# A change to a kernel

A Trainium2 kernel in raw Bass. Each change is traced through the code before it is run; then its result is given, and at the end why.

## The inputs

The reference program's inputs, by name, type and shape:

~~~text
x: float32 [6250, 256]
src: int32 [100000]
dst: int32 [100000]
edge_attr_8: float32 [100000, 8]
edge_type_8: int32 [100000]
L0_gnn_Wq: float32 [256, 256]
L0_gnn_Wk: float32 [256, 256]
L0_gnn_Wv: float32 [256, 256]
L0_gnn_Wo: float32 [256, 256]
L0_ffn_W1: float32 [256, 1024]
L0_ffn_b1: float32 [1024]
L0_ffn_Wg: float32 [1024, 8]
L0_ffn_bg: float32 [8]
L0_ffn_Wd: float32 [8, 1024, 256]
L0_ffn_bd: float32 [8, 256]
L1_gnn_W: float32 [8, 256, 256]
L1_gnn_attn_src: float32 [8, 32]
L1_gnn_attn_dst: float32 [8, 32]
L1_ffn_router_w: float32 [8, 256]
L1_ffn_w1: float32 [8, 256, 256]
L1_ffn_b1: float32 [8, 256]
L1_ffn_w2: float32 [8, 256, 256]
L1_ffn_b2: float32 [8, 256]
~~~

## The kernel

This version passes the check below. Parts that the changes do not touch are left out, as marked.

~~~python
from contextlib import ExitStack
import concourse.bass as bass
from concourse import mybir
ALU = mybir.AluOpType
ACT = mybir.ActivationFunctionType
AX = mybir.AxisListType
F32 = mybir.dt.float32
BF16 = mybir.dt.bfloat16
I32 = mybir.dt.int32
U32 = mybir.dt.uint32
P = 128
N, FEAT, HEADS = 6250, 256, 8
DH = FEAT // HEADS
E = 100000
RELS = 8
EXPERTS = 8
# ... lines 17 to 23 left out
IT = 16
CHUNKS = 16
STEPS = -(-(TILES + LAST_BLOCK) // IT) * IT
ITS = STEPS // IT
SPAD = STEPS + IT
CS = SPAD // CHUNKS
SGROUPS = -(-SPAD // P)
CLEN = CS * P
assert CS * CHUNKS == SPAD
# ... lines 33 to 36 left out
assert BLOCKS <= PACK and PACK ** 4 <= 2 ** 24
QSCALE = float(DH) ** 0.5
LN_EPS = 1e-5
NUMC = FEAT + HEADS
# ... lines 41 to 89 left out
def merge_path(nc, m, d):
    with ExitStack() as ctx:
# ... lines 92 to 112 left out
        pend = ctx.enter_context(nc.psum_tensor("path_pend", [P, 2, 512], F32))
        pjt = ctx.enter_context(nc.psum_tensor("path_pjt", [SGROUPS, P], F32))
# ... lines 115 to 193 left out
        pt = [ctx2.enter_context(nc.psum_tensor(f"turn_p{i}", [P, 512], F32)) for i in range(4)]
# ... lines 195 to 206 left out
        def _(dve):
# ... lines 208 to 214 left out
            link(dve.scalar_tensor_tensor(srcf[:, 0:SPAD], srcf[:, 0:SPAD], float(RELS), typf[:, 0:SPAD], ALU.mult, ALU.add))
            dve.tensor_copy(m.idx_rel[:, :], srcf[:, 0:SPAD])
            link(dve.scalar_tensor_tensor(m.dst_in[:, :], jb[:, :], -float(P), dstf[:, 0:SPAD], ALU.mult, ALU.add))
            link(dve.tensor_scalar(m.outside[:, :], m.dst_in[:, :], -0.5, -BIG, ALU.is_lt, ALU.mult))
            link(dve.tensor_scalar(dstf[:, 0:SPAD], m.dst_in[:, :], P - 0.5, -BIG, ALU.is_gt, ALU.mult))
            link(dve.tensor_tensor(m.outside[:, :], m.outside[:, :], dstf[:, 0:SPAD], ALU.add))
            tm = m.relmask[:, :].rearrange("p (s r) -> p s r", r=RELS)
            for r in range(RELS):
# ... lines 223 to 259 left out
def edge_bias(nc, m, d, S):
    with ExitStack() as ctx:
        s = sems(nc, m, "bias", "pool load link tsel g0 g1 tp tc")
        rows = ctx.enter_context(nc.sbuf_tensor("bias_rows", [P, 2, P * HEADS], F32))
        pt = [ctx.enter_context(nc.psum_tensor(f"bias_p{i}", [P, 4, P], F32)) for i in range(4)]
        Sv = by_head(S)
        n_groups = 2 * SGROUPS
        with nc.Block() as block:
# ... lines 268 to 276 left out
            def _(dve):
                for g in range(n_groups):
# ... lines 279 to 281 left out
                    dve.tensor_tensor(Sv[:, 4 * hh:4 * hh + 4, k * P:k * P + cols], pt[g % 4][:, :, 0:cols],
                                      m.outside[:, k * P:k * P + cols].unsqueeze(1).to_broadcast([P, 4, cols]),
# ... lines 284 to 296 left out
def shared(nc, ctx, m):
# ... lines 298 to 313 left out
    m.outside = sb("outside", [P, SPAD], F32)
    m.relmask = sb("relmask", [P, SPAD * RELS], BF16)
# ... lines 316 to 319 left out
def scores_attention(nc, m, d, S):
    PAIRS = IT // 2
    with ExitStack() as ctx:
        s = sems(nc, m, "dot", "staged pair_used masks turned turned_sb q_rows summed added")
# ... lines 324 to 327 left out
        OH = sb("OH", [P, IT, P], BF16)
        OHT = sb("OHT", [P, IT, P], F32)
        prod = sb("prod", [P, 2, 2 * FEAT], F32)
        ST = sb("ST", [P, IT * HEADS], F32)
        TP = [ctx.enter_context(nc.psum_tensor(f"dot_TP{i}", [P, 1024], BF16)) for i in range(2)]
        QP = [ctx.enter_context(nc.psum_tensor(f"dot_QP{i}", [P, 2 * FEAT], F32)) for i in range(4)]
        with nc.Block() as block:
            @block.gpsimd
            def _(pool):
                with pool.Fori(0, ITS) as it:
                    for u in range(IT):
                        if u % 8 == 0:
                            pool.wait_ge(s["staged"], it * 2 + (u // 8 + 1))
                        if u % 2 == 0:
                            pool.wait_ge(s["pair_used"], it * PAIRS + (u // 2 + 1))
# ... lines 343 to 348 left out
            def _(act):
                def to_sbuf(quad, slot):
                    act.wait_ge(s["turned"], quad + 1)
                    act.copy(OHT[:, 4 * slot:4 * slot + 4, :].rearrange("p a b -> p (a b)"),
                             TP[slot % 2][:, 0:512]).then_inc(s["turned_sb"], 1)
# ... lines 354 to 357 left out
                with act.Fori(0, ITS) as it:
                    for q in range(4):
                        act.wait_ge(s["q_rows"], it * PAIRS + (2 * q + 2))
# ... lines 361 to 365 left out
            def _(pe):
                def turn(quad, slot):
                    pe.wait_ge(s["masks"], quad + 1)
                    for i in range(4):
                        mm = pe.transpose(TP[slot % 2][:, i * P:(i + 1) * P], OH[:, 4 * slot + i, :], m.ident_b[:, :])
                    mm.then_inc(s["turned"], 1)
                for q in range(4):
                    if q >= 2:
                        pe.wait_ge(s["turned_sb"], q - 1)
                    turn(q, q)
                with pe.Fori(0, ITS) as it:
                    for q in range(4):
                        pe.wait_ge(s["turned_sb"], it * 4 + (q + 1))
                        for v in (2 * q, 2 * q + 1):
                            pe.wait_ge(s["pair_used"], it * PAIRS + (v + 1))
                            for i in range(2):
                                u = 2 * v + i
                                blk = pe.value_load(m.jrow[0:1, bass.ds(it * IT + u, 1)], min_val=0, max_val=LAST_BLOCK)
                                mm = pe.matmul(QP[v % 4][:, i * FEAT:(i + 1) * FEAT], OHT[:, u, :],
                                               m.node[:, bass.ds(blk * FEAT, FEAT)], start=True, stop=True)
                            mm.then_inc(s["q_rows"], 1)
                        pe.wait_ge(s["turned_sb"], it * 4 + (3 + q))
                        turn(it * 4 + (4 + q), q)
            @block.vector
            def _(dve):
                def make_masks(step, slot):
                    for i in range(4):
                        ins = dve.tensor_scalar(OH[:, slot + i, :], m.iota_f[:, :], m.dst_in[:, bass.ds(step + i, 1)],
# ... lines 394 to 399 left out
                dve.sem_inc(s["added"], 1)
                with dve.Fori(0, ITS) as it:
                    def sum_heads(v):
                        dve.wait_ge(s["pair_used"], it * PAIRS + (v + 5))
                        if v == 0:
                            dve.wait_ge(s["added"], it + 1)
                        dve.tensor_reduce(ST[:, v * 16:(v + 1) * 16], prod[:, v % 2, :].rearrange("p (a b) -> p a b", b=DH),
                                          AX.X, ALU.add).then_inc(s["summed"], 1)
                    for v in range(PAIRS):
# ... lines 409 to 411 left out
                        dve.wait_ge(s["q_rows"], it * PAIRS + (v + 1))
                        dve.wait_ge(s["summed"], it * PAIRS + (v + 1))
# ... lines 414 to 416 left out
                        dve.tensor_tensor(prod[:, v % 2, :], K[:, at:at + 2, :].rearrange("p a b -> p (a b)"),
                                          QP[v % 4][:, :], ALU.mult).then_inc(s["pair_used"], 1)
                        if v >= 1:
                            sum_heads(v - 1)
                    sum_heads(PAIRS - 1)
                    Sit = by_head(S)[:, :, bass.ds(it * IT, IT)]
                    dve.wait_ge(s["summed"], it * PAIRS + (PAIRS + 2))
                    dve.tensor_tensor(Sit, Sit, ST[:, :].rearrange("p (s h) -> p h s", h=HEADS), ALU.add).then_inc(s["added"], 1)
def segment_softmax(nc, m, S, floor, name):
    with ExitStack() as ctx:
# ... lines 427 to 432 left out
        pt = [ctx.enter_context(nc.psum_tensor(f"{name}_p{i}", [P, 512], F32)) for i in range(4)]
        pr = ctx.enter_context(nc.psum_tensor(f"{name}_pr", [1, P], F32))
        pc = ctx.enter_context(nc.psum_tensor(f"{name}_pc", [P, 1], F32))
        Sv = S[:, :].rearrange("p (hc g) -> p g hc", g=CS)
        QUADS = -(-CS // 4)
        quad = lambda q: range(4 * q, min(4 * q + 4, CS))
        cuts = [0, 14, 27, 40, CS]
        with nc.Block() as block:
            @block.tensor
            def _(pe):
                for q in range(QUADS):
# ... lines 444 to 454 left out
                for q in range(QUADS):
# ... lines 456 to 462 left out
            def _(act):
                for q in range(QUADS):
# ... lines 465 to 472 left out
            def _(dve):
# ... lines 474 to 479 left out
                dve.wait_ge(s["copied"], QUADS)
# ... lines 481 to 506 left out
                for q in range(QUADS):
# ... lines 508 to 511 left out
def aggregate(nc, m, S, table, idx, name):
    LEAD = 4
    PAIRS = IT // 2
    with ExitStack() as ctx:
        s = sems(nc, m, name, "staged masks weighted weights cleared sums added")
        v_in = [new_sem(nc, m, f"{name}_v_in{i}") for i in range(IT)]
        sb = lambda nm, sh, dt: ctx.enter_context(nc.sbuf_tensor(f"{name}_{nm}", sh, dt))
        V = sb("V", [P, IT, FEAT], F32)
        stage = sb("stage", [P, IT], I32)
        OH = sb("OH", [P, IT, P], F32)
        U = sb("U", [P, IT, NUMC], F32)
        AP_ = [ctx.enter_context(nc.psum_tensor(f"{name}_AP{i}", [P, 512], F32)) for i in range(2)]
        SP = [ctx.enter_context(nc.psum_tensor(f"{name}_SP{i}", [P, 512], F32)) for i in range(4)]
        with nc.Block() as block:
            @block.gpsimd
            def _(pool):
                def gather(u, new_half, half, pair):
# ... lines 529 to 534 left out
                    pool.indirect_dma_start(out=V[:, u, :], out_offset=None, in_=table[:, :],
                                            in_offset=bass.IndirectOffsetOnAxis(ap=stage[:, u:u + 1], axis=0)
                                            ).then_inc(v_in[u], 16)
                for u in range(LEAD):
                    gather(u, u == 0, 1, u // 2 + 1)
                with pool.Fori(0, ITS) as it:
                    for a in range(LEAD, LEAD + IT):
                        gather(a % IT, a % 8 == 0, it * 2 + (a // 8 + 1), it * PAIRS + (a // 2 + 1))
            @block.scalar
            def _(act):
                def weights(half, h):
                    w = by_head(S)[:, :, bass.ds(half * 8, 8)].rearrange("p h s -> p s h")
                    act.copy(AP_[h][:, 0:8 * HEADS].rearrange("p (s h) -> p s h", h=HEADS), w).then_inc(s["weights"], 1)
                    act.copy(U[:, 8 * h:8 * h + 8, FEAT:NUMC], w).then_inc(s["weights"], 1)
# ... lines 549 to 564 left out
            def _(pe):
                def sum_step(u, masks, weighted, half, free):
# ... lines 567 to 571 left out
                    pe.wait_ge(s["added"], free)
                    pe.matmul(SP[u % 4][:, 0:NUMC], OH[:, u, :], U[:, u, :], start=True, stop=True).then_inc(s["sums"], 1)
                for u in range(LEAD):
                    sum_step(u, u + 1, u // 2 + (PAIRS + 1), 1, u + 1)
                with pe.Fori(0, ITS) as it:
                    for a in range(LEAD, LEAD + IT):
                        sum_step(a % IT, it * IT + (a + 1), it * PAIRS + (a // 2 + PAIRS + 1), it * 2 + (a // 8 + 1),
                                 it * IT + (a + 1))
            @block.vector
            def _(dve):
                def make_mask(step, slot):
                    dve.tensor_scalar(OH[:, slot, :], m.iota_f[:, :], m.dst_in[:, bass.ds(step, 1)], None,
                                      ALU.is_equal).then_inc(s["masks"], 1)
                def weigh(v, rows_in, half):
                    if v % 4 == 0:
                        dve.wait_ge(s["weights"], half * 2)
                    for u in (2 * v, 2 * v + 1):
                        dve.wait_ge(v_in[u], rows_in)
                    at = 2 * v
                    dve.tensor_tensor(U[:, at:at + 2, 0:FEAT].rearrange("p s (a b) -> p s a b", b=DH),
                                      V[:, at:at + 2, :].rearrange("p s (a b) -> p s a b", b=DH),
                                      AP_[(v // 4) % 2][:, (v % 4) * 16:(v % 4 + 1) * 16].rearrange(
                                          "p (s a) -> p s a", a=HEADS).unsqueeze(3).to_broadcast([P, 2, HEADS, DH]),
                                      ALU.mult).then_inc(s["weighted"], 1)
                dve.memset(m.node[:, :], 0.0).then_inc(s["cleared"], 1)
                dve.wait_ge(s["cleared"], 1)
                dve.sem_inc(s["weighted"], PAIRS)
                dve.sem_inc(s["added"], 4)
                for u in range(2 * LEAD):
                    make_mask(u, u)
                for v in range(2):
                    weigh(v, 16, 1)
                with dve.Fori(0, ITS) as it:
                    _, packed = nc.values_load_multi_w_load_instructions(
                        m.jquad[0:1, bass.ds(it * (IT // 4), IT // 4)], engines=[mybir.EngineType.DVE],
                        min_val=0, max_val=PACK ** 4 - 1)
                    for q in range(4):
                        for i in range(4):
                            u = 4 * q + i
                            if i % 2 == 0:
                                v = u // 2 + LEAD // 2
                                weigh(v % PAIRS, it * 16 + 16 * (v // PAIRS + 1), it * 2 + (v // 4 + 1))
                            dve.wait_ge(s["sums"], it * IT + (u + 1))
                            dve.wait_ge(s["added"], it * IT + (u + 4))
                            blk = nc.s_assert_within((packed[q] >> (6 * i)) & (PACK - 1), 0, LAST_BLOCK,
                                                     skip_runtime_bounds_check_because="each is a step's block number")
                            acc = m.node[:, bass.ds(blk * NUMC, NUMC)]
                            dve.tensor_tensor(acc, acc, SP[u % 4][:, 0:NUMC], ALU.add).then_inc(s["added"], 1)
                            if i % 2 == 0:
                                for n in (u + 2 * LEAD, u + 2 * LEAD + 1):
# ... lines 622 to 632 left out
def has(t, count):
    return not isinstance(t, int) or 0 <= t < count
def need(eng, sem, value):
    if not isinstance(value, int) or value > 0:
        eng.wait_ge(sem, value)
# ... lines 638 to 651 left out
def norm_front(nc, m, ctx, name, tiles, banks=2):
# ... lines 653 to 660 left out
    T = [ctx.enter_context(nc.psum_tensor(f"{name}_T{i}", [P, 512], F32)) for i in range(banks)]
    f.T = [T[i * (banks - 1)][:, (2 - banks) * i * FEAT:(2 - banks) * i * FEAT + FEAT] for i in range(2)]
# ... lines 663 to 678 left out
def front_turn(pe, m, f, t, i):
    if has(t, f.tiles):
        pe.wait_ge(f.s["normed"], t + 1)
        need(pe, f.s["yT"], t + 1 - f.banks)
        for k in range(2):
            mm = pe.transpose(f.T[i][:, k * P:(k + 1) * P], f.Y[:, i, k * P:(k + 1) * P], m.ident[:, :])
        mm.then_inc(f.s["turned"], 1)
def front_copy(eng, copy, f, t, i, used, per=1):
    if has(t, f.tiles):
        eng.wait_ge(f.s["turned"], t + 1)
        need(eng, used, (t - 1) * per)
        copy(f.YT[:, i, :], f.T[i][:, 0:FEAT]).then_inc(f.s["yT"], 1)
def project_attention(nc, m, d):
    with ExitStack() as ctx:
# ... lines 693 to 697 left out
        W = sb("W", [P, 2, 3 * FEAT], F32)
        X = sb("X", [P, 2, FEAT], F32)
        KV = sb("KV", [P, 2, 2 * FEAT], F32)
        Q = [ctx.enter_context(nc.psum_tensor(f"qkv_Q{i}", [P, 512], F32)) for i in range(2)]
        KVP = [ctx.enter_context(nc.psum_tensor(f"qkv_KV{i}", [P, 512], F32)) for i in range(2)]
        LEAD = 5
        with nc.Block() as block:
            @block.sync
            def _(sp):
                for k in range(2):
                    sp.dma_start(W[:, k, :], d["wqkv"][k * P:(k + 1) * P, :]).then_inc(s["w"], 16)
# ... lines 709 to 723 left out
                pipeline(sp, body, LEAD, 1, BLOCKS)
            @block.gpsimd
            def _(pool):
                pipeline(pool, lambda t, i: front_scale(pool, m, f, t + 4, i), LEAD, 1, BLOCKS)
            @block.scalar
            def _(act):
# ... lines 730 to 735 left out
                pipeline(act, body, LEAD, 1, BLOCKS)
            @block.vector
            def _(dve):
# ... lines 739 to 747 left out
                pipeline(dve, body, LEAD, 1, BLOCKS)
            @block.tensor
            def _(pe):
                pe.wait_ge(s["w"], 32)
                def body(t, i):
                    if has(t, BLOCKS):
# ... lines 754 to 756 left out
                        for k in range(2):
                            pe.matmul(Q[i][:, 0:FEAT], f.YT[:, i, k * P:(k + 1) * P], W[:, k, 0:FEAT],
                                      start=(k == 0), stop=(k == 1))
                        for k in range(2):
                            mm = pe.matmul(KVP[i][:, :], f.YT[:, i, k * P:(k + 1) * P], W[:, k, FEAT:],
# ... lines 762 to 764 left out
                pipeline(pe, body, LEAD, 1, BLOCKS)
# ... lines 766 to 778 left out
def attend_and_route(nc, m, d):
    KC = HID // P
    with ExitStack() as ctx:
# ... lines 782 to 798 left out
        TO = ctx.enter_context(nc.psum_tensor("gate_TO", [P, 512], F32))
        OUT = ctx.enter_context(nc.psum_tensor("gate_OUT", [P, 512], F32))
        LG = ctx.enter_context(nc.psum_tensor("gate_LG", [P, 512], F32))
        HB = [ctx.enter_context(nc.psum_tensor(f"gate_HB{i}", [P, 512], F32)) for i in range(2)]
        LOADS = 7
        LEAD = 6
        node = lambda t, a, b: m.node[:, bass.ds(t * NUMC + a, b - a)]
        with nc.Block() as block:
            @block.sync
            def _(sp):
# ... lines 809 to 833 left out
                pipeline(sp, body, LEAD, 1, BLOCKS)
                sp.wait_ge(s["filled"], 16 * 8)
            @block.gpsimd
            def _(pool):
                pool.memset(zeros[:, :], 0.0).then_inc(s["zeroed"], 1)
                pipeline(pool, lambda t, i: front_scale(pool, m, f, t + 4, i), LEAD, 1, BLOCKS)
            @block.scalar
            def _(act):
# ... lines 842 to 850 left out
                pipeline(act, body, LEAD, 1, BLOCKS)
            @block.tensor
            def _(pe):
# ... lines 854 to 881 left out
                pipeline(pe, body, LEAD, 1, BLOCKS)
            @block.vector
            def _(dve):
                dve.wait_ge(s["w"], 16 * LOADS)
                def body(t, i):
# ... lines 887 to 909 left out
                    if has(n, BLOCKS):
                        dve.tensor_scalar(r[:, i, :], node(n, FEAT, NUMC), 1e-30, None, ALU.max).then_inc(s["clipped"], 1)
# ... lines 912 to 919 left out
                pipeline(dve, body, LEAD, 1, BLOCKS)
# ... lines 921 to 931 left out
def sort_by_expert(nc, m, d):
    BE = BLOCKS * EXPERTS
    with ExitStack() as ctx:
# ... lines 935 to 948 left out
        before = sb("before", [P, P], F32)
# ... lines 950 to 956 left out
        WITHIN = ctx.enter_context(nc.psum_tensor("sort_within", [P, 512], F32))
        TOTAL = ctx.enter_context(nc.psum_tensor("sort_total", [P, 512], F32))
# ... lines 959 to 1021 left out
def scatter_rows(nc, m, d):
    SLOTS = 5
    ROUNDS = BLOCKS // SLOTS
    assert ROUNDS * SLOTS == BLOCKS
# ... lines 1026 to 1067 left out
def expert_of_sorted(nc, m, d):
    KC = HID // P
    with ExitStack() as ctx:
# ... lines 1071 to 1082 left out
        T = [ctx.enter_context(nc.psum_tensor(f"exp_T{i}", [P, 512], F32)) for i in range(2)]
        HB = [ctx.enter_context(nc.psum_tensor(f"exp_HB{i}", [P, 512], F32)) for i in range(2)]
        RB = [ctx.enter_context(nc.psum_tensor(f"exp_RB{i}", [P, 512], F32)) for i in range(2)]
        LOADS = 4 + KC
        LEAD = 4
        with nc.Block() as block:
            @block.sync
            def _(sp):
# ... lines 1091 to 1111 left out
                pipeline(sp, body, LEAD, 2, SORTED)
            @block.scalar
            def _(act):
# ... lines 1115 to 1123 left out
                pipeline(act, body, LEAD, 2, SORTED)
            @block.tensor
            def _(pe):
                pe.wait_ge(s["w"], 16 * LOADS)
                def body(t, i):
# ... lines 1129 to 1142 left out
                    if has(n, SORTED):
                        slot_wait(pe, y_in[i], n, 16)
                        need(pe, s["yT"], n - 1)
                        for k in range(2):
                            mm = pe.transpose(T[i][:, k * P:(k + 1) * P], Y[:, i, k * P:(k + 1) * P], m.ident[:, :])
                        mm.then_inc(s["turned"], 1)
                pipeline(pe, body, LEAD, 2, SORTED)
            @block.vector
            def _(dve):
                def body(t, i):
# ... lines 1153 to 1158 left out
                    if has(n, SORTED):
                        dve.wait_ge(s["turned"], n + 1)
                        need(dve, s["hidden"], (n - 1) * 2)
                        dve.tensor_copy(YT[:, i, :], T[i][:, 0:FEAT]).then_inc(s["yT"], 1)
                pipeline(dve, body, LEAD, 2, SORTED)
def project_relations(nc, m, d):
    RH = RELS * HEADS
    COLS = RELS * FEAT + 2 * RH
    with ExitStack() as ctx:
# ... lines 1168 to 1175 left out
        WN = sb("WN", [P, 2, RELS * FEAT], F32)
# ... lines 1177 to 1180 left out
        H = sb("H", [P, 2, RELS * NUMC], F32)
        HP = [ctx.enter_context(nc.psum_tensor(f"pr_H{i}", [P, 512], F32)) for i in range(4)]
        SP_ = [ctx.enter_context(nc.psum_tensor(f"pr_S{i}", [P, 512], F32)) for i in range(2)]
        fold = lambda h, r: SP_[h][:, r * 2 * HEADS:(r + 1) * 2 * HEADS]
        h_rows = d["h_tab"].rearrange("(n r) c -> n (r c)", r=RELS)
        by_rel = lambda i: H[:, i, :].rearrange("p (r c) -> p r c", c=NUMC)
        node = lambda t: m.node[:, bass.ds(t * NUMC, FEAT)]
        LEAD = 7
        with nc.Block() as block:
            @block.sync
            def _(sp):
                for k in range(2):
                    sp.dma_start(WX[:, k, 0:RELS * FEAT], d["wr_t"][k * P:(k + 1) * P, :]).then_inc(s["w"], 16)
# ... lines 1194 to 1213 left out
                pipeline(sp, body, LEAD, 1, BLOCKS)
            @block.gpsimd
            def _(pool):
# ... lines 1217 to 1226 left out
                pipeline(pool, body, LEAD, 1, BLOCKS)
            @block.scalar
            def _(act):
# ... lines 1230 to 1237 left out
                pipeline(act, body, LEAD, 1, BLOCKS)
            @block.vector
            def _(dve):
# ... lines 1241 to 1247 left out
                for h in range(2):
                    for j in range(2):
                        at = RELS * FEAT + j * RH
                        dve.tensor_copy(WX[:, h, at:at + RH].rearrange("p (r h) -> p r h", h=HEADS),
                                        SP_[h][:, 0:2 * RH].rearrange("p (r h) -> p r h", h=2 * HEADS)[
                                            :, :, j * HEADS:(j + 1) * HEADS]).then_inc(s["folded"], 1)
                def body(t, i):
# ... lines 1255 to 1271 left out
                    if has(t, BLOCKS):
                        dve.wait_ge(s["sc_mm"], t + 1)
                        need(dve, s["rows_free"], t - 1)
                        dve.tensor_copy(by_rel(i)[:, :, FEAT:NUMC],
                                        SP_[i][:, 0:RH].rearrange("p (r h) -> p r h", h=HEADS)).then_inc(s["sc_out"], 1)
                        dve.tensor_copy(m.sd[:, bass.ds(t * RH, RH)].rearrange("p (h r) -> p h r", r=RELS),
                                        SP_[i][:, RH:2 * RH].rearrange("p (r h) -> p h r", h=HEADS)).then_inc(s["d_out"], 1)
                pipeline(dve, body, LEAD, 1, BLOCKS)
            @block.tensor
            def _(pe):
                pe.wait_ge(s["w"], 64)
                pe.wait_ge(s["link"], 4)
                for h in range(2):
                    for r in range(RELS):
# ... lines 1286 to 1290 left out
                def body(t, i):
                    if has(t, BLOCKS):
# ... lines 1293 to 1295 left out
                        for k in range(2):
                            mm = pe.matmul(SP_[i][:, 0:2 * RH], f.YT[:, i, k * P:(k + 1) * P], WX[:, k, RELS * FEAT:],
# ... lines 1298 to 1306 left out
                pipeline(pe, body, LEAD, 1, BLOCKS)
def run_tables(nc, m, d):
    with ExitStack() as ctx:
# ... lines 1310 to 1317 left out
        pl = ctx.enter_context(nc.psum_tensor("runs_pl", [2 * SGROUPS, P], F32))
# ... lines 1319 to 1367 left out
def thirds(eng, body, periods):
    assert periods % 3 == 0
# ... lines 1370 to 1372 left out
        for i in range(3):
            body(it * 3 + (3 + i), i, it + 1)
    for k in range(periods - 3, periods):
        body(k, k % 3, k // 3)
def landed(turn, back):
    return turn + (1 if back else 0)
def relational_layer(nc, m, d):
    RH = RELS * HEADS
    NEG_SLOPE = 0.2
    FLOOR = 0.0
    G = ITS
    PERIODS = G + 2
    RING = 3
# ... lines 1386 to 1391 stand in the diff
        v_in = [new_sem(nc, m, f"rel_v_in{i}") for i in range(RING)]
        runs_in = [new_sem(nc, m, f"rel_runs_in{i}") for i in range(RING)]
        sb = lambda nm, sh, dt: ctx.enter_context(nc.sbuf_tensor(f"rel_{nm}", sh, dt))
        V = sb("V", [P, RING * IT, NUMC], F32)
        stage = sb("stage", [P, RING * IT], I32)
        OH = sb("OH", [P, RING * IT, P], F32)
        OHT = sb("OHT", [P, IT, P], F32)
        prod = sb("prod", [P, 8 * RH], F32)
        ST = sb("ST", [P, IT * HEADS], F32)
        S1 = sb("S1", [P, IT * HEADS], F32)
        SG = sb("SG", [P, HEADS * IT], F32)
        A = sb("A", [P, P], F32)
        B = sb("B", [P, P], F32)
        EX = sb("EX", [P, P], F32)
        runs = sb("runs", [P, RING, 3 * P], F32)
        lw = sb("lw", [1, RING, HEADS * IT + 1], F32)
        lb = sb("lb", [1, RING, HEADS, IT], F32)
        carry = sb("carry", [1, HEADS, IT], F32)
        ahead = sb("ahead", [1, HEADS * IT], F32)
        back = sb("back", [1, HEADS * IT + 1], F32)
# ... lines 1412 to 1424 stand in the diff
                                      skip_runtime_bounds_check_because="each is a step's block number")
        def blocks_of(g, engine):
            return nc.values_load_multi_w_load_instructions(m.jquad[0:1, bass.ds(g * QUADS, QUADS)], engines=[engine],
                                                            min_val=0, max_val=PACK ** 4 - 1)[1]
        with nc.Block() as block:
            @block.sync
            def _(sp):
                def body(k, i, turn):
                    if has(k, G):
                        need(sp, s["rows_f"], (k - RING + 1) * 3)
                        hold(sp, m)
                        for h in range(HEADS):
                            sp.dma_start(runs[h * IT:(h + 1) * IT, i, :], d["runs"][bass.ds(k * IT, IT), :]).then_inc(runs_in[i], 16)
# ... lines 1438 to 1446 left out
            def _(pool):
                def body(k, i, turn):
                    if has(k, G):
                        pool.wait_ge(s["staged"], k + 1)
                        for u in range(IT):
                            if u % 2 == 0:
                                need(pool, s["sums"], (k - RING) * IT + (u + 2))
                                hold(pool, m)
                            pool.indirect_dma_start(out=V[:, i * IT + u, :], out_offset=None, in_=d["h_tab"][:, :],
                                                    in_offset=bass.IndirectOffsetOnAxis(ap=stage[:, i * IT + u:i * IT + u + 1], axis=0)
                                                    ).then_inc(v_in[i], 16)
                thirds(pool, body, PERIODS)
            @block.scalar
            def _(act):
                def restage(k, i):
                    if has(k, G):
# ... lines 1463 to 1469 stand in the diff
                    g, j = k - 1, (i + 2) % 3
                    to_sbuf(k, 0)
                    if has(g, G):
                        act.wait_ge(v_in[j], landed(turn, j != 2) * (16 * IT))
                    restage(k + 2, j)
                    to_sbuf(k, 1)
                    to_sbuf(k, 2)
                    to_sbuf(k, 3)
                    if has(g, G):
                        act.wait_ge(s["neg"], g + 1)
                        act.activation(EX[:, :], B[:, :], ACT.Exp, scale=-1.0).then_inc(s["exp"], 1)
                        act.wait_ge(s["fac_in"], g + 1)
                        act.activation(fac[0:1, 2, :], fac[0:1, 1, :], ACT.Exp, scale=-1.0).then_inc(s["fac_out"], 1)
                        act.wait_ge(s["w_turned"], g + 1)
                        act.copy(V[:, j * IT:(j + 1) * IT, FEAT:NUMC], W.rearrange("p (h s) -> p s h", s=IT)).then_inc(s["w_copied"], 1)
                        act.wait_ge(s["factor"], g + 1)
                        act.copy(FAC[:, :], pfac).then_inc(s["rescaled"], 1)
                for n in range(2):
                    restage(n, n)
                thirds(act, body, PERIODS)
            @block.tensor
            def _(pe):
                def turn_masks(k, i, q):
                    if has(k, G):
                        pe.wait_ge(s["masks"], k * QUADS + (q + 1))
                        need(pe, s["turned_sb"], k * QUADS + (q - 1))
# ... lines 1496 to 1507 stand in the diff
                    if has(c, G):
# ... lines 1509 to 1515 stand in the diff
                    c, n = k - 2, (i + 1) % 3
                    packed = blocks_of(k, mybir.EngineType.PE) if has(k, G) else None
# ... lines 1518 to 1523 stand in the diff
                    turn_masks(k, i, 1)
                    sum_pair(c, n, 2)
                    if has(g, G):
                        pe.wait_ge(s["scan"], 2 * g + 2)
                        pe.transpose(row_f, A[:, 0:1], m.ident[:, :])
                        pe.transpose(row_l, A[:, P - 1:P], m.ident[:, :]).then_inc(s["rows"], 1)
                    turn_masks(k, i, 2)
                    sum_pair(c, n, 3)
                    turn_masks(k, i, 3)
                    sum_pair(c, n, 4)
                    if has(g, G):
                        pe.wait_ge(s["row_sums"], 2 * g + 2)
                        hold(pe, m)
                        pe.transpose(col_f, ahead[0:1, :], m.ident[0:1, 0:1])
# ... lines 1538 to 1552 stand in the diff
                def masks(k, i, q):
                    if has(k, G):
                        need(dve, s["sums"], (k - RING) * IT + (4 * q + 4))
                        at = i * IT + 4 * q
                        dve.tensor_tensor(OH[:, at:at + 4, :], m.iota_f[:, :].unsqueeze(1).to_broadcast([P, 4, P]),
                                          m.dst_in[:, bass.ds(k * IT + 4 * q, 4)].unsqueeze(2).to_broadcast([P, 4, P]),
# ... lines 1559 to 1579 stand in the diff
                        rows = V[:, at:at + 2, 0:FEAT].rearrange("p s (a b) -> p s a b", b=DH)
                        dve.tensor_tensor(rows, rows, V[:, at:at + 2, FEAT:NUMC].unsqueeze(3).to_broadcast([P, 2, HEADS, DH]),
                                          ALU.mult).then_inc(s["weighted"], 1)
                def rescale(c, packed):
                    if has(c, G):
                        dve.wait_ge(s["rescaled"], c + 1)
                        need(dve, s["added"], c * IT)
                        first = blk_of(packed, 0) * NUMC
                        acc = m.node[:, bass.ds(first, FEAT)].rearrange("p (h c) -> p h c", c=DH)
                        dve.scalar_tensor_tensor(acc, FAC[:, :].unsqueeze(2).to_broadcast([P, HEADS, DH]), 1.0, acc, ALU.add, ALU.mult
                                                 ).then_inc(s["rescale"], 1)
                        den = m.node[:, bass.ds(first + FEAT, HEADS)]
                        dve.scalar_tensor_tensor(den, FAC[:, :], 1.0, den, ALU.add, ALU.mult).then_inc(s["rescale"], 1)
                def score(g, j, turn):
                    if has(g, G):
                        dve.wait_ge(v_in[j], landed(turn, j != 2) * (16 * IT))
                        dve.wait_ge(s["st"], g + 1)
                        dve.tensor_tensor(steps_heads(S1[:, :]), steps_heads(ST[:, :]), V[:, j * IT:(j + 1) * IT, FEAT:NUMC],
# ... lines 1598 to 1601 left out
                def scan_rows(g, j, turn):
                    if has(g, G):
                        dve.wait_ge(runs_in[j], landed(turn, j != 2) * (16 * 3 * HEADS))
                        dve.wait_ge(s["sg_turned"], g + 1)
                        dve.tensor_tensor_scan(A[:, :], runs[:, j, 0:P], T, -BIG, ALU.add, ALU.max).then_inc(s["scan"], 1)
                        dve.wait_ge(s["scan"], 2 * g + 1)
                        dve.tensor_tensor_scan(A[:, ::-1], runs[:, j, P:0:-1], A[:, ::-1], -BIG, ALU.add, ALU.max).then_inc(s["scan"], 1)
                def chain_rows(g, j):
                    if has(g, G):
                        dve.wait_ge(s["rows"], g + 1)
                        dve.tensor_copy(carry[0:1, :, 1:IT], row_l.rearrange("p (h s) -> p h s", s=IT)[:, :, 0:IT - 1]).then_inc(s["rows_l"], 1)
                        dve.tensor_tensor_scan(back[0:1, HEADS * IT - 1::-1], lb[0:1, j, :, :].rearrange("p h s -> p (h s)")[:, ::-1],
                                               row_f[:, ::-1], -BIG, ALU.add, ALU.max).then_inc(s["row_sums"], 1)
# ... lines 1615 to 1617 left out
                def maxima(g, j):
                    if has(g, G):
                        dve.wait_ge(s["cols"], g + 1)
                        dve.scalar_tensor_tensor(B[:, :], runs[:, j, P:2 * P], col_f, A[:, :], ALU.add, ALU.max).then_inc(s["most"], 1)
                        dve.wait_ge(s["most"], 2 * g + 1)
                        dve.scalar_tensor_tensor(B[:, :], runs[:, j, 2 * P:3 * P], col_l, B[:, :], ALU.add, ALU.max).then_inc(s["most"], 1)
                        dve.wait_ge(s["most"], 2 * g + 2)
                        dve.scalar_tensor_tensor(B[:, :], B[:, :], FLOOR, T, ALU.max, ALU.subtract).then_inc(s["neg"], 1)
                        old = carry[0:1, :, 0]
                        link = LoopLink(dve, s["rows_f"], g, 3)
# ... lines 1628 to 1631 left out
                        link(dve.scalar_tensor_tensor(old, ahead[0:1, IT - 1::IT], lw[0:1, j, HEADS * IT:HEADS * IT + 1],
                                                      row_l[:, IT - 1::IT], ALU.add, ALU.max))
                def factor(g):
                    if has(g, G):
                        dve.wait_ge(s["fac_out"], g + 1)
                        dve.tensor_scalar(fac[0:1, 3, :], fac[0:1, 2, :], -1.0, None, ALU.add).then_inc(s["fac_less"], 1)
                def outside(k):
                    if has(k, G):
                        dve.wait_ge(s["reduced"], 2 * k + 2)
                        dve.tensor_tensor(steps_heads(ST[:, :]), steps_heads(ST[:, :]),
                                          m.outside[:, bass.ds(k * IT, IT)].unsqueeze(2).to_broadcast([P, IT, HEADS]),
                                          ALU.add).then_inc(s["st"], 1)
                dve.memset(lw[0:1, :, 0:HEADS * IT:IT], -BIG)
                dve.memset(lb[0:1, :, :, IT - 1:IT], -BIG)
                dve.memset(carry[0:1, :, 0:1], -BIG)
                dve.memset(back[0:1, HEADS * IT:HEADS * IT + 1], -BIG)
                dve.memset(m.node[:, :], 0.0).then_inc(s["cleared"], 1)
                dve.wait_ge(s["cleared"], 1)
# ... lines 1650 to 1669 stand in the diff
                        if v == 1:
                            masks(k, i, 2)
                        if v == 2:
                            masks(k, i, 3)
                            chain_rows(g, j)
# ... lines 1675 to 1684 stand in the diff
    CH = 2 * EXPERTS
    ROUTE, MIX, SUMS = 16, EXPERTS + 1, 3
    with ExitStack() as ctx:
        s = sems(nc, m, "moe", "w summed x3 based logits route powed c_turned cT bias_out hidden gelu experts mixed stored")
        x_in = [new_sem(nc, m, f"moe_x_in{i}") for i in range(2)]
        sb = lambda nm, sh, dt: ctx.enter_context(nc.sbuf_tensor(f"moe_{nm}", sh, dt))
        f = norm_front(nc, m, ctx, "moe", BLOCKS, banks=1)
        Wr = sb("Wr", [P, 2, EXPERTS], F32)
        W1 = sb("W1", [P, 2, EXPERTS * FEAT], F32)
        b1 = sb("b1", [P, CH], F32)
        W2 = sb("W2", [P, 2, EXPERTS * FEAT], F32)
        b2 = sb("b2", [EXPERTS, FEAT], F32)
        X = sb("X", [P, 2, FEAT], F32)
        HT = sb("HT", [P, CH, P], F32)
# ... lines 1699 to 1708 left out
        SMALL = ctx.enter_context(nc.psum_tensor("moe_SMALL", [P, 512], F32))
        bias_out, logits, c_turned = SMALL[:, 0:FEAT], SMALL[:, FEAT:FEAT + EXPERTS], SMALL[0:EXPERTS, 384:384 + P]
        HB = [ctx.enter_context(nc.psum_tensor(f"moe_HB{i}", [P, 512], F32)) for i in range(2)]
        YE = [ctx.enter_context(nc.psum_tensor(f"moe_YE{i}", [P, 512], F32)) for i in range(PAIRS)]
        node = lambda t, a=0, b=FEAT: m.node[:, bass.ds(t * NUMC + a, b - a)]
        LOADS = 8
        LEAD = 7
        with nc.Block() as block:
            @block.sync
            def _(sp):
# ... lines 1719 to 1735 left out
                pipeline(sp, body, LEAD, 1, BLOCKS)
                sp.wait_ge(s["stored"], 16 * BLOCKS)
            @block.gpsimd
            def _(pool):
# ... lines 1740 to 1745 left out
                pipeline(pool, body, LEAD, 1, BLOCKS)
            @block.scalar
            def _(act):
                act.wait_ge(s["w"], 16 * LOADS)
                def body(t, i):
                    if has(t, BLOCKS):
                        for c in range(CH):
                            g = c // 4
                            if c % 4 == 0:
                                act.wait_ge(s["hidden"], t * PAIRS + (g + 1))
                                need(act, s["experts"], t * PAIRS + (g + 1 - PAIRS))
                            act.activation(HT[:, c, :], HB[g % 2][:, (c % 4) * P:(c % 4 + 1) * P], ACT.Gelu,
                                           bias=b1[:, c:c + 1]).then_inc(s["gelu"], 1)
                pipeline(act, body, LEAD, 1, BLOCKS)
            @block.tensor
            def _(pe):
                pe.wait_ge(s["w"], 16 * LOADS)
                def hidden(t, i, g):
                    if has(t, BLOCKS):
                        if g == 0:
                            pe.wait_ge(f.s["yT"], t + 1)
                        need(pe, s["gelu"], t * CH + (4 * g - 4))
# ... lines 1768 to 1772 left out
                def expert_pair(t, g):
                    if has(t, BLOCKS):
                        pe.wait_ge(s["gelu"], t * CH + (4 * g + 4))
# ... lines 1776 to 1781 left out
                def body(t, i):
                    hidden(t, i, 0)
                    expert_pair(t - 1, PAIRS - 1)
# ... lines 1785 to 1807 left out
                pipeline(pe, body, LEAD, 1, BLOCKS)
            @block.vector
            def _(dve):
                dve.wait_ge(s["w"], 16 * LOADS)
                def mix_pair(t, i, g):
                    if has(t, BLOCKS):
                        link = LoopLink(dve, s["mixed"], t, MIX)
                        link.n = 2 * g
                        dve.wait_ge(s["experts"], t * PAIRS + (g + 1))
# ... lines 1817 to 1819 left out
                def route(n, j):
# ... lines 1821 to 1837 left out
                    assert link.n == ROUTE
                def body(t, i):
                    j = (i + 1) % 2
                    n = t - 1
                    mix_pair(n, j, PAIRS - 1)
# ... lines 1843 to 1860 left out
                    if has(n, BLOCKS):
                        link = LoopLink(dve, s["summed"], n, SUMS)
                        link(dve.tensor_scalar(r[:, :], node(n, FEAT, NUMC), 1e-12, None, ALU.add))
# ... lines 1864 to 1873 left out
                    front_copy(dve, dve.tensor_copy, f, t + 2, i, s["hidden"], PAIRS)
                    mix_pair(t, i, 2)
                pipeline(dve, body, LEAD, 1, BLOCKS)
def program(nc, d):
    with ExitStack() as ctx:
# ... lines 1879 to 1886 left out
        m.node = ctx.enter_context(nc.sbuf_tensor("node", [P, BLOCKS * NUMC], F32))
# ... lines 1888 to 1905 left out
        with ExitStack() as routes:
# ... lines 1907 to 1919 left out
            m.sd = sb("sd", [P, BLOCKS * RELS * HEADS], F32)
# ... lines 1921 to 1927 left out
LAYOUT = {
    "wqkv": lambda g: stacked([g["L0_gnn_Wq"].T, g["L0_gnn_Wk"].T, g["L0_gnn_Wv"].T]),
    "wo": lambda g: g["L0_gnn_Wo"].T,
    "w1": lambda g: g["L0_ffn_W1"],
    "b1": lambda g: g["L0_ffn_b1"].reshape(HID // P, P).T,
# ... lines 1933 to 1936 left out
    "wr_t": lambda g: g["L1_gnn_W"].transpose(2, 0, 1).reshape(FEAT, RELS * FEAT),
    "wr_n": lambda g: g["L1_gnn_W"].transpose(1, 0, 2).reshape(FEAT, RELS * FEAT),
    "att": lambda g: stacked([g["L1_gnn_attn_src"].reshape(2, P).T, g["L1_gnn_attn_dst"].reshape(2, P).T]),
    "router": lambda g: g["L1_ffn_router_w"].T,
    "m1": lambda g: g["L1_ffn_w1"].transpose(1, 0, 2).reshape(FEAT, EXPERTS * FEAT),
    "mb1": lambda g: g["L1_ffn_b1"].reshape(EXPERTS * 2, P).T,
# ... lines 1943 to 1948 left out
SCRATCH = {
# ... lines 1950 to 1959 left out
    "h_tab": ((NPAD * RELS, NUMC), F32),
# ... lines 1961 to 1993 left out
~~~

## The check

Each version is built for the chip and then run in the instruction-level simulator with its race detector on. The run must end, and the outputs must be finite and agree with the reference within bounds. A version can fail by a data race, a semaphore race, a deadlock, NaN or inf, wrong values, a read of memory that it has not written, or a refusal by the build. The simulator fills memory that was never written with NaN and refuses most reads of bytes that still belong to an earlier tile. The race detector takes semaphore waits and drains, with what follows from them, as order. Queue order serves between TensorE's matmuls and transposes, except in the row-tile case below; on another engine it does not order a compute instruction's write after an earlier compute instruction's read, whatever the distance. It also counts as data races, when nothing orders them, two engines on one PSUM bank and 32-partition quadrant, reads included; two matmuls from different row tiles of one tiling mode into one bank and quadrant; and two Pool instructions in which different Q7 cores both read or both write the same 16 partitions, the cores being counted from each operand's start partition. A wait on an engine's compute instruction covers its earlier compute instructions. Most reads of SBUF or PSUM bytes last written under another tensor's name are refused, padding included.

## Change 1, to the kernel above

~~~diff
--- before.py
+++ after.py
@@ -1386,6 +1386,8 @@
     PAIRS = IT // 2
     QUADS = IT // 4
     SUMS = 3
+    assert SUMS == RING and IT % SUMS == 1
+    LEAD = 3
     with ExitStack() as ctx:
         s = sems(nc, m, "rel", "staged masks turned turned_sb q_rows q_used reduced scored st sg_turned scan rows row_sums rows_l "
                  "cols most neg exp w_turned w_copied rows_f fac_in fac_out fac_less factor rescaled rescale weighted sums added cleared")
@@ -1412,13 +1414,12 @@
         fac = sb("fac", [1, 4, HEADS], F32)
         FAC = sb("FAC", [P, HEADS], F32)
         TP = [ctx.enter_context(nc.psum_tensor(f"rel_TP{i}", [P, 512], F32)) for i in range(2)]
-        QP = ctx.enter_context(nc.psum_tensor("rel_QP", [P, 8 * RH], F32))
-        GT = ctx.enter_context(nc.psum_tensor("rel_GT", [P, 512], F32))
-        SMALL = ctx.enter_context(nc.psum_tensor("rel_SMALL", [P, 512], F32))
+        QP = [ctx.enter_context(nc.psum_tensor(f"rel_QP{i}", [P, 8 * RH], F32)) for i in range(2)]
+        CH = ctx.enter_context(nc.psum_tensor("rel_CH", [P, 512], F32))
         SP = [ctx.enter_context(nc.psum_tensor(f"rel_SP{i}", [P, 512], F32)) for i in range(SUMS)]
-        T, W = GT[:, 0:P], GT[:, P:2 * P]
-        row_f, row_l = SMALL[0:1, 0:P], SMALL[0:1, P:2 * P]
-        col_f, col_l, pfac = SMALL[:, 256:257], SMALL[:, 257:258], SMALL[:, 264:264 + HEADS]
+        T, W = CH[:, 0:P], CH[:, P:2 * P]
+        row_f, row_l = CH[0:1, 2 * P:3 * P], CH[0:1, 3 * P:4 * P]
+        col_f, col_l, pfac = CH[:, P:P + 1], CH[:, P + 1:P + 2], CH[:, 2 * P:2 * P + HEADS]
         steps_heads = lambda a: a.rearrange("p (s h) -> p s h", h=HEADS)
         def blk_of(packed, u):
             return nc.s_assert_within((packed[u // 4] >> (6 * (u % 4))) & (PACK - 1), 0, LAST_BLOCK,
@@ -1463,7 +1464,7 @@
                         act.copy(stage[:, i * IT:(i + 1) * IT], m.idx_rel[:, bass.ds(k * IT, IT)]).then_inc(s["staged"], 1)
                 def to_sbuf(k, q):
                     if has(k, G):
-                        need(act, s["q_rows"], (k - 1) * 2 + (q // 2 + 1))
+                        need(act, s["q_rows"], (k - 1) * QUADS + (q + 1))
                         act.wait_ge(s["turned"], k * QUADS + (q + 1))
                         act.copy(OHT[:, 4 * q:4 * q + 4, :].rearrange("p a b -> p (a b)"), TP[q % 2][:, :]).then_inc(s["turned_sb"], 1)
                 def body(k, i, turn):
@@ -1496,12 +1497,13 @@
                         for n in range(4):
                             mm = pe.transpose(TP[q % 2][:, n * P:(n + 1) * P], OH[:, i * IT + 4 * q + n, :], m.ident[:, :])
                         mm.then_inc(s["turned"], 1)
-                def dst_rows(k, packed, h):
+                def dst_rows(k, packed, q):
                     if has(k, G):
-                        pe.wait_ge(s["turned_sb"], k * QUADS + (2 * h + 2))
-                        need(pe, s["q_used"], k * 2 + h)
-                        for u in range(8 * h, 8 * h + 8):
-                            mm = pe.matmul(QP[:, (u % 8) * RH:(u % 8 + 1) * RH], OHT[:, u, :],
+                        pe.wait_ge(s["turned_sb"], k * QUADS + (q + 1))
+                        if q % 2 == 0:
+                            need(pe, s["q_used"], (k - 1) * 2 + (q // 2 + 1))
+                        for u in range(4 * q, 4 * q + 4):
+                            mm = pe.matmul(QP[q // 2][:, (u % 8) * RH:(u % 8 + 1) * RH], OHT[:, u, :],
                                            m.sd[:, bass.ds(blk_of(packed, u) * RH, RH)], start=True, stop=True)
                         mm.then_inc(s["q_rows"], 1)
                 def sum_pair(c, j, v):
@@ -1509,7 +1511,7 @@
                         pe.wait_ge(s["weighted"], c * PAIRS + (v + 1))
                         for u in (2 * v, 2 * v + 1):
                             need(pe, s["added"], c * IT + (u + 1 - SUMS))
-                            pe.matmul(SP[u % SUMS][:, 0:NUMC], OH[:, j * IT + u, :], V[:, j * IT + u, :],
+                            pe.matmul(SP[(j + u) % SUMS][:, 0:NUMC], OH[:, j * IT + u, :], V[:, j * IT + u, :],
                                       start=True, stop=True).then_inc(s["sums"], 1)
                 def body(k, i, turn):
                     g, j = k - 1, (i + 2) % 3
@@ -1518,6 +1520,7 @@
                     sum_pair(c, n, 0)
                     if has(g, G):
                         pe.wait_ge(s["scored"], g + 1)
+                        need(pe, s["rescaled"], g)
                         pe.transpose(T, SG[:, :], m.ident[:, :]).then_inc(s["sg_turned"], 1)
                     turn_masks(k, i, 0)
                     sum_pair(c, n, 1)
@@ -1538,15 +1541,19 @@
                         pe.transpose(col_l, back[0:1, 1:HEADS * IT + 1], m.ident[0:1, 0:1]).then_inc(s["cols"], 1)
                     dst_rows(k, packed, 0)
                     sum_pair(c, n, 5)
+                    dst_rows(k, packed, 1)
                     if has(g, G):
+                        pe.wait_ge(s["rows_f"], 3 * g + 3)
                         pe.wait_ge(s["exp"], g + 1)
                         pe.transpose(W, EX[:, :], m.ident[:, :]).then_inc(s["w_turned"], 1)
                     sum_pair(c, n, 6)
-                    dst_rows(k, packed, 1)
+                    dst_rows(k, packed, 2)
                     if has(g, G):
                         pe.wait_ge(s["fac_less"], g + 1)
+                        pe.wait_ge(s["w_copied"], g + 1)
                         pe.matmul(pfac, OH[0:1, j * IT, :], fac[0:1, 3, :], start=True, stop=True).then_inc(s["factor"], 1)
                     sum_pair(c, n, 7)
+                    dst_rows(k, packed, 3)
                 thirds(pe, body, PERIODS)
             @block.vector
             def _(dve):
@@ -1559,21 +1566,21 @@
                                           ALU.is_equal).then_inc(s["masks"], 1)
                 def dst_scores(k, h):
                     if has(k, G):
-                        dve.wait_ge(s["q_rows"], k * 2 + (h + 1))
+                        dve.wait_ge(s["q_rows"], k * QUADS + (2 * h + 2))
                         need(dve, s["reduced"], k * 2 + h)
                         rel = m.relmask[:, bass.ds(k * (IT * RELS) + h * RH, RH)].rearrange("p (a r) -> p a r", r=RELS)
                         dve.tensor_tensor(prod[:, :].rearrange("p (a h r) -> p a h r", h=HEADS, r=RELS),
-                                          QP[:, :].rearrange("p (a h r) -> p a h r", h=HEADS, r=RELS),
+                                          QP[h][:, :].rearrange("p (a h r) -> p a h r", h=HEADS, r=RELS),
                                           rel.unsqueeze(2).to_broadcast([P, 8, HEADS, RELS]), ALU.mult).then_inc(s["q_used"], 1)
                         dve.wait_ge(s["q_used"], k * 2 + (h + 1))
                         dve.tensor_reduce(ST[:, h * RH:(h + 1) * RH], prod[:, :].rearrange("p (c r) -> p c r", r=RELS),
                                           AX.X, ALU.add).then_inc(s["reduced"], 1)
-                def add(c, packed, u):
+                def add(c, j, packed, u):
                     if has(c, G):
                         dve.wait_ge(s["sums"], c * IT + (u + 1))
                         need(dve, s["added"], c * IT + u)
                         acc = m.node[:, bass.ds(blk_of(packed, u) * NUMC, NUMC)]
-                        dve.tensor_tensor(acc, acc, SP[u % SUMS][:, 0:NUMC], ALU.add).then_inc(s["added"], 1)
+                        dve.tensor_tensor(acc, acc, SP[(j + u) % SUMS][:, 0:NUMC], ALU.add).then_inc(s["added"], 1)
                 def weigh(c, j, v):
                     if has(c, G) and v < PAIRS:
                         at = j * IT + 2 * v
@@ -1650,20 +1657,21 @@
                 def body(k, i, turn):
                     g, j = k - 1, (i + 2) % 3
                     c, n = k - 2, (i + 1) % 3
+                    dst_scores(g, 1)
                     packed = blocks_of(c, mybir.EngineType.DVE) if has(c, G) else None
-                    if has(c, G):
-                        dve.wait_ge(s["w_copied"], c + 1)
-                    weigh(c, n, 0)
+                    outside(g)
                     score(g, j, turn)
+                    rescale(c, packed)
                     masks(k, i, 0)
-                    rescale(c, packed)
-                    weigh(c, n, 1)
                     if has(c, G):
                         dve.wait_ge(s["rescale"], 2 * c + 2)
                     for v in range(PAIRS):
-                        add(c, packed, 2 * v)
-                        add(c, packed, 2 * v + 1)
-                        weigh(c, n, v + 2)
+                        if v == PAIRS - 1:
+                            weigh(g, j, 0)
+                            weigh(g, j, 1)
+                        add(c, n, packed, 2 * v)
+                        add(c, n, packed, 2 * v + 1)
+                        weigh(c, n, v + LEAD)
                         if v == 0:
                             masks(k, i, 1)
                             scan_rows(g, j, turn)
@@ -1675,10 +1683,12 @@
                         if v == 4:
                             maxima(g, j)
                         if v == 5:
+                            factor(g)
+                        if v == 6:
                             dst_scores(k, 0)
-                            factor(g)
-                    dst_scores(k, 1)
-                    outside(k)
+                            if has(g, G):
+                                dve.wait_ge(s["w_copied"], g + 1)
+                    weigh(g, j, 2)
                 thirds(dve, body, PERIODS)
 def feed_forward_top2(nc, m, d):
     PAIRS = EXPERTS // 2
~~~

### Trace

1. The hunks, in order.
   - Constants: `LEAD = 3`, plus an assert on SUMS, RING and IT.
   - PSUM: `QP` becomes two tensors. `GT` and `SMALL` merge into `CH`, where T is columns 0:128, W 128:256, row_f 256:384, row_l 384:512, col_f/col_l 128 and 129, and pfac 256:264.
   - ACT: `to_sbuf` waits `q_rows` per quad.
   - PE: `dst_rows` works per quad into `QP[q // 2]`. The SP index becomes `(j + u) % SUMS`. New waits are on `rescaled`, `rows_f` and `w_copied`, and `dst_rows` is called four times.
   - DVE: `dst_scores` uses `QP[h]`, and `add` takes the slot.
   - DVE body: `dst_scores(g, 1)` and `outside(g)` move to the next period. The first three weighs of g move into the end of period k, and the `w_copied` wait moves to v == 6.

2. Build. 16 % 3 = 1 and SUMS = RING = 3, so the assert holds. QP is 8·64 = 512 fp32, one bank. The banks are TP 2 + QP 2 + CH 1 + SP 3 = 8, all of PSUM and no more. row_l ends at column 512, the end of the bank. The operand kinds per instruction are unchanged, with at most one PSUM tensor input each.

3. Can two engines meet on bank CH? The Trainium skill's PSUM page says any two engines on one bank × quadrant collide, reads included. The chain for one g is:
   - PE writes T after `scored` g+1 and `rescaled` g. The latter is ACT's copy of pfac for g−1, the last CH access of the previous round.
   - DVE's first scan reads T after `sg_turned`. PE writes row_f and row_l after `scan` 2g+2.
   - DVE reads row_l and row_f after `rows`. PE writes col_f and col_l after `row_sums` 2g+2, which covers the earlier `tensor_copy`.
   - DVE `maxima` reads col_f, col_l and T after `cols`, then row_l in its last link.
   - PE writes W after `pe.wait_ge(s["rows_f"], 3 * g + 3)`. ACT reads W after `w_turned`.
   - PE writes pfac after `w_copied` g+1. ACT reads it after `factor`, then raises `rescaled`.
   
   Each handover has a wait. Lines 1615-1617 and 1628-1631 are left out. The count of 3 per g agrees with `LoopLink(dve, s["rows_f"], g, 3)` and with the sync queue's own wait in threes, and the printed final link holds the last printed row_l read.

4. Does an overlay destroy live data in CH? col_f sits in W, but W is written only after `rows_f` 3g+3, when `maxima` is done. pfac overlays row_f on partition 0, whose reader (`row_sums`) finished earlier. T survives until the `neg` instruction, because the col and row transposes write other columns. Each start flag clears bits only, not data, and nothing accumulates here, so sharing the zero region does no harm.

5. QP and OHT, k = 0, 1 and a middle k. `dst_rows(0, 0)` needs q_used −1, skipped. `dst_rows(1, 0)` needs q_used 1 = `dst_scores(0, 0)`, and `dst_rows(1, 2)` needs 2 = `dst_scores(0, 1)`. Odd quads write the half of the bank opened by the even quad, and DVE reads `QP[h]` only at q_rows 4k+2h+2. Quads 4 to 7 map to columns (u % 8)·64 = 256 onward. `to_sbuf(k, q)` needs q_rows 4(k−1)+q+1, exactly the quad matmuls that read OHT quarter q. No overlap remains.

6. SP ring. The slot of c is n = (i+1)%3 = c%3, and (n+u)%3 = (16c+u)%3, since 16 ≡ 1. PE at step 16c+u waits added ≥ 16c+u−2, so step 16c+u−3, the previous user of that bank, is added. Example c = 1, u = 0: bank 1, previous user step 13, wait added ≥ 14. Because `weigh(g, j, 0)` now precedes `add(c, n, packed, 14)`, the old u % 3 index would have lost its cover. The new index restores it, and `add` receives n, the same slot as `sum_pair`.

7. Weigh order. Period k with c runs pairs 3..7 at v = 0..4, then pairs 0, 1 of g at v = 7 and pair 2 at the end. In the next period c' = g and n' = j, starting with pair 3. So `weighted` rises as 8c+1, 8c+2, ... in PE's order. For g the wait `w_copied` g+1 stands at v == 6 before them, and `score(g)` has waited for `v_in[j]`. Removing the wait on `w_copied` c+1 therefore exposes nothing, as it was met one period earlier. At k = 1 (g = 0, c = −1) the adds are skipped and the weighs still run. At k = G+1, g = G is skipped.

8. Is there a deadlock around the w_copied wait? At v = 6 DVE has first to pass adds 12 and 13, which need `sum_pair(c, n, 6)`, after the W transpose on PE.
   - W needs rows_f and exp, both from `maxima` at v = 4, and `dst_rows(k, packed, 1)`, which needs turned_sb 4k+2, already demanded by quad 3's turn.
   - sum 6 needs weighted 8c+7 (v = 3) and added 16c+11 (v = 5).
   - `dst_scores(k, 0)` needs q_rows 4k+2, ahead of W.
   - w_copied then needs only ACT, whose fac_in came at v = 4.
   - factor on PE needs fac_less (v = 5) and w_copied. sum 7 follows with added 16c+13, given at v = 6. Adds 14 and 15 then pass.
   
   Earlier: sum 0 has weighted 8c+1 from the last period, then T needs `scored`, which DVE gives before `add` 0. sum 3 follows quad 2's turn, whose masks came at v = 1. chain_rows at v = 2 needs rows, after sum 2. sum 5 feeds v = 5. No cycle appears.

9. Top of the next period: `dst_scores(g, 1)` needs q_rows 4g+4 from PE's last block of the previous period. `outside(g)` waits reduced 2g+2, and score waits st g+1. `rescale` waits rescaled c+1, which depends on the previous period only. The last half is handled at k = G, inside the G+2 periods.

10. Same-engine hazards on DVE. `dst_scores(k, 0)` overwrites ST after `score(g)` read it. The intervening sg_turned wait follows PE's wait on scored g+1, which orders it. prod is guarded by reduced 2k+h. FAC: ACT rewrites it after fac_less g+1, issued after `rescale(c)`, whose completion that covers. B: ACT's exp read of g precedes w_copied g+1, awaited before the next `maxima`. fac row 3: PE's read precedes rescaled, awaited by the next `rescale`.

11. Weighing. The riskiest new access is the W transpose over col_f/col_l in the one shared bank, closed by the `rows_f` 3g+3 wait. Next is SP reuse across periods, closed by (j + u) % SUMS. Residual doubt lies in the unseen link lines of `chain_rows` and `maxima`. The forecast is a pass.

Verdict before the run: it passes the check (chance of passing: 90 in 100).

### Result

The version passed the check. It also gave the right result on a Trainium2 chip.

## Why change 1 passed

A near version failed with a data race:

~~~text
PsumBankConflict: PSUM bank conflict (core 0): PE WRITE(rel_CH) and the earlier DVE READ(rel_CH) both use PSUM bank 4, partitions 0-31, and nothing orders them: the earlier instruction is DVE instruction #5277 and engine PE is only synchronized with DVE instructions through #5273.
[cut]
~~~

From that version to this one:

~~~diff
--- before.py
+++ after.py
@@ -1387,4 +1387,5 @@
     QUADS = IT // 4
     SUMS = 3
+    assert SUMS == RING and IT % SUMS == 1
     LEAD = 3
     with ExitStack() as ctx:
@@ -1511,5 +1512,5 @@
                         for u in (2 * v, 2 * v + 1):
                             need(pe, s["added"], c * IT + (u + 1 - SUMS))
-                            pe.matmul(SP[u % SUMS][:, 0:NUMC], OH[:, j * IT + u, :], V[:, j * IT + u, :],
+                            pe.matmul(SP[(j + u) % SUMS][:, 0:NUMC], OH[:, j * IT + u, :], V[:, j * IT + u, :],
                                       start=True, stop=True).then_inc(s["sums"], 1)
                 def body(k, i, turn):
@@ -1543,4 +1544,5 @@
                     dst_rows(k, packed, 1)
                     if has(g, G):
+                        pe.wait_ge(s["rows_f"], 3 * g + 3)
                         pe.wait_ge(s["exp"], g + 1)
                         pe.transpose(W, EX[:, :], m.ident[:, :]).then_inc(s["w_turned"], 1)
@@ -1574,10 +1576,10 @@
                         dve.tensor_reduce(ST[:, h * RH:(h + 1) * RH], prod[:, :].rearrange("p (c r) -> p c r", r=RELS),
                                           AX.X, ALU.add).then_inc(s["reduced"], 1)
-                def add(c, packed, u):
+                def add(c, j, packed, u):
                     if has(c, G):
                         dve.wait_ge(s["sums"], c * IT + (u + 1))
                         need(dve, s["added"], c * IT + u)
                         acc = m.node[:, bass.ds(blk_of(packed, u) * NUMC, NUMC)]
-                        dve.tensor_tensor(acc, acc, SP[u % SUMS][:, 0:NUMC], ALU.add).then_inc(s["added"], 1)
+                        dve.tensor_tensor(acc, acc, SP[(j + u) % SUMS][:, 0:NUMC], ALU.add).then_inc(s["added"], 1)
                 def weigh(c, j, v):
                     if has(c, G) and v < PAIRS:
@@ -1668,6 +1670,6 @@
                             weigh(g, j, 0)
                             weigh(g, j, 1)
-                        add(c, packed, 2 * v)
-                        add(c, packed, 2 * v + 1)
+                        add(c, n, packed, 2 * v)
+                        add(c, n, packed, 2 * v + 1)
                         weigh(c, n, v + LEAD)
                         if v == 0:
~~~

PE's W transpose and DVE's `maxima` meet in the one bank of `CH`. The trap is that `pe.wait_ge(s["exp"], g + 1)` covers DVE only as far as `neg`: ACT waits for `neg`, then raises `exp`. After `neg`, `maxima` still issues its `rows_f` links, and the last one reads `row_l[:, IT - 1::IT]`, which now lies in `CH`. Other columns give no safety: the Trainium skill's PSUM page says two engines on one bank and 32-partition quadrant collide, reads included.

The near version lacked `pe.wait_ge(s["rows_f"], 3 * g + 3)`. Its message shows a PE write of `rel_CH` against a DVE read on partitions 0-31, with PE covered through #5273 and the read at #5277. The names behind the ids are not printed. Likely #5273 is `neg`, #5277 the final link and the write the W transpose. `row_l` sits on partition 0, inside the named quadrant.

In the kernel before the change, `row_l` lay in `SMALL` and W in `GT`, two tensors a bank wide each, so no wait was needed.

The near version also kept `SP[u % SUMS]`: step 0 of a group reuses step 15's bank, while PE waits only for added 16c-2 and `weigh(g, j, 0)` precedes add 14. The index `(j + u) % SUMS` makes that wait enough. No run shows this second fault.

The trace in hindsight. The forecast was right. Step 3 decided it, by listing each handover of `CH` and placing the W write after `rows_f` 3g+3; step 6 closed the other real risk, the SP bank across groups. One phrase in step 5 is false: "Quads 4 to 7 map to columns"; only quads 0 to 3 exist, and it is steps u = 4 to 7 that start at column 256. The remaining counts recompute. Step 3 rested on left-out lines for the three `rows_f` increments, and step 10 on the left-out end of `score` for where `scored` is raised. The pass settles both doubts for the checker, and the chip run gave the right result.

To carry over. When PSUM tensors are merged into one bank, check for every write that its wait covers the other engine's last read anywhere in that bank and quadrant, including reads issued after the instruction whose result the writer needs.
